# A change to a kernel

A Trainium2 kernel in raw Bass. Each change is traced through the code before it is run; then its result is given, and at the end why.

## The inputs

From the reference program:

~~~python
kernel_name = 'mk_adj_resnorm_d2_adj_r2_a21315'
_drawn_inputs = setup_inputs
def setup_inputs(seed: int=0):
    np.random.seed(seed)
    _w = jnp.asarray
    def _rec_inputs():
        import jax
        import jax.numpy as jnp
        _gk = jax.random.key(seed)
        x = -0.000929 + 1 * jax.random.normal(jax.random.fold_in(_gk, 1), (4096, 128), jnp.float32)
        _a = jax.random.bernoulli(jax.random.fold_in(_gk, 2), 0.000976562, (4096, 4096))
        _af = _a.astype(jnp.float32)
        adj = _af
        return (x, adj)
    x, adj = _rec_inputs()
    def _L0_gnn_setup():
        import jax, jax.numpy as jnp
        import numpy as np
        N, D = (4096, 128)
        EDGE_PROB = 0.005
        COS_EPS = 1e-08
        key = jax.random.key(seed)
        kx, ka = jax.random.split(key)
        x = jax.random.normal(kx, (N, D), dtype=jnp.float32)
        adj = (jax.random.uniform(ka, (N, N)) < EDGE_PROB).astype(jnp.float32)
        return {'t': jnp.float32(0.0), 'x': x, 'adj': adj, 'alpha': jnp.float32(0.5), 'beta': jnp.float32(1.0)}
    _L0_gnn_all = _L0_gnn_setup()
    _L0_gnn_in = {k: v for k, v in _L0_gnn_all.items() if k in ('t', 'alpha', 'beta')}
    del _L0_gnn_all
    def _L1_gnn_setup():
        import jax, jax.numpy as jnp
        import numpy as np
        N = 8192
        IN_DIM = 128
        OUT_DIM = 128
        key = jax.random.key(seed)
        k1, k2, k3 = jax.random.split(key, 3)
        X = jax.random.normal(k1, (N, IN_DIM), dtype=jnp.float32)
        adjm = jax.random.uniform(k2, (N, N), dtype=jnp.float32)
        stdv = float(np.sqrt(2.0 / (IN_DIM + OUT_DIM)))
        weights = jax.random.uniform(k3, (IN_DIM, OUT_DIM), dtype=jnp.float32, minval=-stdv, maxval=stdv)
        return {'X': X, 'adjm': adjm, 'weights': weights}
    _L1_gnn_all = _L1_gnn_setup()
    _L1_gnn_in = {k: v for k, v in _L1_gnn_all.items() if k in ('weights',)}
    del _L1_gnn_all
    return {'x': x, 'adj': adj, 'L0_gnn_t': _L0_gnn_in['t'], 'L0_gnn_alpha': _L0_gnn_in['alpha'], 'L0_gnn_beta': _L0_gnn_in['beta'], 'L1_gnn_weights': _L1_gnn_in['weights']}
def setup_inputs(seed=0):
    import zlib
    import numpy as np
    out = dict(_drawn_inputs(seed))
    spreads = {}
    factors = {}
    for name, (base, spread) in spreads.items():
        noise = np.random.default_rng([zlib.crc32(name.encode()), seed]).standard_normal(out[name].shape)
        drawn = base * np.exp(spread * noise) if base else spread * noise
        out[name] = jnp.asarray(drawn.astype(out[name].dtype))
    for name, factor in factors.items():
        out[name] = (out[name] * factor).astype(out[name].dtype)
    return out
~~~

## The kernel

This version passes the check below. Parts that the changes do not touch are left out, as marked.

~~~python
from contextlib import ExitStack
import concourse.bass as bass
from concourse import mybir
ALU = mybir.AluOpType
ACT = mybir.ActivationFunctionType
AX = mybir.AxisListType
F32 = mybir.dt.float32
F16 = mybir.dt.float16
F8 = mybir.dt.float8e4
U8 = mybir.dt.uint8
U32 = mybir.dt.uint32
I32 = mybir.dt.int32
P = 128
K = 4
BANK = 512
BYTE_ONE = 64
BYTE_F8 = 2.0
XN_SCALE = 64.0
# ... lines 19 to 23 left out
LOWEST = -3.0e38
def two_layer_gnn(nc, x, adj, alpha, beta, weights, out):
    N, D = x.shape
    R = N // P
    B = R // K
    CH = 1024
    C = N // CH
    TC = CH // P
    H = N // BANK
    TH = BANK // P
    LAG = 3
    G = 4
    assert D == P and C == 4 and H == 8 and R == 32 and B == 8
    with ExitStack() as ctx:
        def sb(name, shape, dt):
            return ctx.enter_context(nc.sbuf_tensor(name, shape, dt))
        def psum(name, shape, dt):
# ... lines 41 to 71 stand in the diff
        rpow2 = col[:, 20:22]
        std = col[:, 22:24]
        sign_beta, top = c(24), c(25)
        table_loads = [c(26), c(27), c(28)]
        rstd = sb("rstd", [P, 2], F32)
        ps_s = psum("ps_s", [P, 2, BANK], F32)
        ps_e = psum("ps_e", [P, 4, BANK], F32)
        ps_acc = psum("ps_acc", [P, BANK], F32)
        ps_at = psum("ps_at", [P, BANK], F32)
        x_loaded = [sem(f"x_loaded{q}") for q in range(C)]
# ... lines 82 to 89 stand in the diff
        norms2_done = sem("norms2_done")
# ... lines 91 to 93 left out
        xn_done = [sem(f"xn_done{q}") for q in range(C)]
# ... lines 95 to 100 left out
        top_done = sem("top_done")
# ... lines 102 to 108 left out
        x_scaled = sem("x_scaled")
        x_hi = sem("x_hi")
        x_lo = sem("x_lo")
        u_init = sem("u_init")
        cast_done = sem("cast_done")
        pack_step = sem("pack_step")
        packed_done = sem("packed_done")
        adj_turned = sem("adj_turned")
        adj_stored = sem("adj_stored")
        s_done = sem("s_done")
        scores_done = sem("scores_done")
        max_done = sem("max_done")
        exp_done = sem("exp_done")
        e_turned = sem("e_turned")
        e_hi = sem("e_hi")
        e_lo = sem("e_lo")
# ... lines 125 to 128 left out
        deg_done = sem("deg_done")
        deg_root = sem("deg_root")
# ... lines 131 to 133 left out
        y_lo = sem("y_lo")
        staged = sem("staged")
# ... lines 136 to 152 left out
        x_v = x.rearrange("(b p k) d -> p b (k d)", p=P, k=K)
# ... lines 154 to 209 stand in the diff
                sp.wait_ge(out_done, b * K + K)
                sp.dma_start(out_v[b], u_b[:, b, :]).then_inc(out_stored, 16)
            for part, r in ((slice(0, 3 * D), R - 1), (slice(3 * D, 4 * D), R)):
                sp.wait_ge(out_done, r)
                sp.dma_start(out_v[B - 1, :, part], u_b[:, B - 1, part]).then_inc(out_stored, 16)
            sp.wait_ge(out_stored, 16 * (B + 1))
        @block.gpsimd
        def _(pool):
            nc.gpsimd.memset(ones2, 1.0)
            nc.gpsimd.memset(ident[:, :], 0.0).then_inc(ident_zero, 1)
            pool.wait_ge(ident_zero, 1)
            nc.gpsimd.affine_select(out=ident[:, :], in_=ident[:, :], compare_op=ALU.not_equal, fill=1.0, base=0,
                                    pattern=[[-1, P]], channel_multiplier=1).then_inc(ident_done, 1)
# ... lines 223 to 229 stand in the diff
                if not first:
                    pool.wait_ge(s_done, r * H - H)
                nc.gpsimd.tensor_tensor(xn_signed[:, q, :, :], xn_parts[:, :, bass.ds(r * P, P)],
                                        sign_beta.unsqueeze(2).to_broadcast([P, 2, P]), ALU.mult).then_inc(signed, 1)
# ... lines 234 to 247 stand in the diff
            pool.wait_ge(sign_done, 1)
            pool.wait_ge(xnt_lo, 1)
            sign_block(0, 0, first=True)
# ... lines 251 to 301 stand in the diff
                act.wait_ge(norms2_done, q + 1)
                nc.scalar.activation(norm[:, q * TC:(q + 1) * TC], norm[:, q * TC:(q + 1) * TC], ACT.Sqrt,
                                     scale=1.0 / (XN_SCALE * XN_SCALE)).then_inc(root_done, 1)
# ... lines 305 to 312 stand in the diff
            squares(0)
# ... lines 314 to 321 left out
            for g in range(H):
                act.wait_ge(xnt_turned, g + 1)
                nc.scalar.activation(xn_parts[:, 0, g * BANK:(g + 1) * BANK], ps_e[:, g % 4, :],
                                     ACT.Copy).then_inc(xnt_hi, 1)
                if g % 2 == 1:
                    cast((g // 2 + 1) // C, (g // 2 + 1) // C, (g // 2 + 1) % C, first=True)
            act.wait_ge(small_loaded, 32)
# ... lines 329 to 381 stand in the diff
            def turned_out(r, n):
                act.wait_ge(x1_done, r + 1)
                nc.scalar.activation(u[:, r, :], x1_now[:, n, :], ACT.Copy).then_inc(x1_kept, 1)
                act.wait_ge(x1_turned, r + 1)
                nc.scalar.activation(x1t[:, n % 2, :], ps_s[:, n % 2, 0:P], ACT.Copy).then_inc(x1t_done, 1)
            def xw_high(r, n):
                act.wait_ge(xw_done, r + 1)
                nc.scalar.activation(x_parts[:, r, 0:D], xw_ps[n % 2][:, 0:P], ACT.Copy,
                                     scale=w_up).then_inc(xw_hi, 1)
            def step(r, n, lag):
                if lag >= 5:
                    xw_high(r - 5, (n + 3) % G)
                if lag >= 4:
                    turned_out(r - 4, n)
                root(r, n % 2, 0)
# ... lines 397 to 418 left out
        def _(dve):
# ... lines 420 to 427 left out
            link(nc.vector.tensor_scalar(sign_beta, beta_c, 0.0, 2.0, ALU.is_ge, ALU.mult))
            link(nc.vector.tensor_scalar(sign_beta, sign_beta, -1.0, None, ALU.add))
            nc.vector.tensor_scalar(abs_beta, beta_c, sign_beta, None, ALU.mult).then_inc(sign_done, 1)
            def norms2(q):
# ... lines 432 to 438 stand in the diff
            def rnorm(q):
                dve.wait_ge(root_done, q + 1)
                nc.vector.reciprocal(norm_r[:, q * TC:(q + 1) * TC], norm[:, q * TC:(q + 1) * TC]).then_inc(rnorm_done, 1)
# ... lines 442 to 448 stand in the diff
                dve.wait_ge(xnt_hi, g + 1)
                nc.vector.tensor_tensor(xn_parts[:, 1, g * BANK:(g + 1) * BANK], ps_e[:, g % 4, :],
                                        xn_parts[:, 0, g * BANK:(g + 1) * BANK], ALU.subtract).then_inc(xnt_lo, 1)
# ... lines 452 to 475 left out
            link(nc.vector.tensor_scalar(pow2, ps_at[:, 2 * P:2 * P + 2], 1e-30, 1e30, ALU.max, ALU.min))
            link(nc.vector.tensor_scalar(pow2.bitcast(I32), pow2.bitcast(I32), 0x7F800000, None, ALU.bitwise_and))
            link(nc.vector.reciprocal(rpow2, pow2))
            nc.vector.tensor_scalar(x_up, rpow2[:, 0:1], X_SCALE / XN_SCALE, None, ALU.mult).then_inc(scales_done, 1)
# ... lines 480 to 508 stand in the diff
                                               eT_parts[:, h % 4, 0, :], ALU.mult, ALU.subtract).then_inc(e_lo, 1)
            def attn_add(r):
                dve.wait_ge(attn_part, r * H + H)
                dve.wait_ge(total_done, 3 * r + 3)
                nc.vector.scalar_tensor_tensor(u[:, r, :], ps_acc[:, 0:D], gain, u[:, r, :],
                                               ALU.mult, ALU.add).then_inc(u_half, 1)
# ... lines 515 to 524 stand in the diff
                else:
                    dve.wait_ge(total_done, 3 * r + 2)
                    ins = nc.vector.tensor_scalar(gain, r_total, attn_scale, None, ALU.mult)
# ... lines 528 to 534 stand in the diff
            nc.vector.tensor_scalar(u_scale, pow2[:, 0:1], sigma, -XN_SCALE / X_SCALE,
                                    ALU.mult, ALU.mult).then_inc(sigma_done, 1)
            link(nc.vector.tensor_scalar(w_up, rpow2[:, 1:2], W_SCALE, None, ALU.mult))
            link(nc.vector.tensor_scalar(w_down, pow2[:, 1:2], 1.0 / (W_SCALE * BYTE_F8), None, ALU.mult))
# ... lines 539 to 549 stand in the diff
                        nc.vector.tensor_scalar(dis[:, :], dis[:, :], 1.0 / BYTE_ONE, 1.0,
                                                ALU.mult, ALU.max).then_inc(deg_done, 1)
                    if degrees and h == 4:
                        dve.wait_ge(deg_root, 1)
# ... lines 554 to 602 stand in the diff
                dve.wait_ge(bn_done, r + (base + 1))
                nc.vector.bn_aggr(mv[:, q, :], stats[:, :]).wait_op(sign_done, 1, "sem-ge").then_inc(var_done, 1)
            def head0(r, n):
                nc.vector.scalar_tensor_tensor(u[:, r, :], ps_e[:, n, 0:D], dis_out[:, bass.ds(r, 1)], u[:, r, :],
# ... lines 607 to 619 left out
            def normalise(r, n, base, wait=True):
# ... lines 621 to 627 left out
                nc.vector.tensor_scalar(x1_now[:, n, :] if base == 0 else u[:, r, :], u[:, r, :],
                                        mean[q], rstd[:, q:q + 1], ALU.subtract,
                                        ALU.mult).then_inc(x1_done if base == 0 else out_done, 1)
            def xw_low(r, n):
# ... lines 632 to 655 stand in the diff
            dve.wait_ge(x1_kept, R)
# ... lines 657 to 673 stand in the diff
            pe.wait_ge(ident_done, 1)
# ... lines 675 to 678 left out
            for g in range(H):
                if g >= 4:
                    keep_busy(3)
                pe.wait_ge(xn_done[g // 2], 1)
                if g >= 4:
# ... lines 684 to 690 stand in the diff
                    pe.wait_ge(great_done, 1)
                    nc.tensor.transpose(ps_at[0:2, 0:P], great, ident[:, :]).then_inc(great_turned, 1)
                if g == 6:
# ... lines 694 to 707 stand in the diff
                    pe.wait_ge(xnt_lo, max(h + 1, 6) if h >= 2 else h + 1)
                if h == 0:
                    pe.wait_ge(signed, r + 1)
                if start and h in (4, 5):
                    pe.wait_ge(scores_done, h - 3)
                elif not start:
                    pe.wait_ge(scores_done, r * H + (h - 1))
                o = h * BANK
                for part, other in ((0, 0), (0, 1), (1, 0)):
# ... lines 717 to 730 stand in the diff
                pe.wait_ge(e_lo, r * H + (h + 1))
                if h == 0 and not start:
                    pe.wait_ge(attn_read, r)
                if start and h % 2 == 0:
                    pe.wait_ge(x_lo, h // 2 + 1)
                for n in range(TH):
                    t = TH * h + n
                    nc.tensor.matmul(ps_acc[:, 0:2 * D], eT_parts[:, h % 4, 0, n * P:(n + 1) * P], x_parts[:, t, :],
                                     start=(t == 0), stop=(t == R - 1), skip_group_check=True)
# ... lines 740 to 773 stand in the diff
                                        start=(t == 0), stop=(t == R - 1))
            def turn_x1(r, n):
                pe.wait_ge(x1_done, r + 1)
                nc.tensor.transpose(ps_s[:, n % 2, 0:P], x1_now[:, n, :], ident[:, :]).then_inc(x1_turned, 1)
            def x1_w(r, n):
                pe.wait_ge(x1t_done, r + 1)
# ... lines 780 to 789 stand in the diff
                        turn_x1(r - G, n)
                ins.then_inc(rows_done, 1)
                if layer == 0:
                    x1_w(r - G, n)
            y_tiles = [y_parts[:, t, :, :] for t in range(R)]
# ... lines 795 to 804 stand in the diff
                for n in range(G):
                    whole_row(r + n, n, y_tiles, 0)
            def first_tiles(r, moments):
                for t in range(R - 2 * G):
# ... lines 809 to 823 stand in the diff
            last_tiles(0)
# ... lines 825 to 847 left out
~~~

## The check

Each version is built for the chip and then run in the instruction-level simulator with its race detector on. The run must end, and the outputs must be finite and agree with the reference within bounds. A version can fail by a data race, a semaphore race, a deadlock, NaN or inf, wrong values, a read of memory that it has not written, or a refusal by the build. The simulator fills memory that was never written with NaN and refuses most reads of bytes that still belong to an earlier tile.

## Change 1, to the kernel above

~~~diff
--- before.py
+++ after.py
@@ -41,31 +41,34 @@
             return ctx.enter_context(nc.psum_tensor(name, shape, dt))
         def sem(name):
             return ctx.enter_context(nc.semaphore(name))
-        adjT = sb("adjT", [P, R, B, P], U32)
-        land = sb("land", [P, 2, CH], F32)
+        packT = sb("packT", [P, R, CH // K], U32)
+        stage = sb("stage", [P, G, N // K], U32)
+        land = sb("land", [P, C, CH], F32)
+        x_keep = sb("x_keep", [P, R, D], F32)
         adj_bytes = sb("adj_bytes", [P, 2, N], U8)
         x_parts = sb("x_parts", [P, R, 2 * D], F16)
         xn_parts = sb("xn_parts", [P, 2, N], F16)
         xn_signed = sb("xn_signed", [P, 2, 2, P], F16)
-        scores = sb("scores", [P, N], F32)
+        scores = sb("scores", [P, 2, N], F32)
         u = sb("u", [P, R, D], F32)
         eT_parts = sb("eT_parts", [P, 4, 2, BANK], F16)
         ident = sb("ident", [P, P], F32)
-        col = sb("col", [P, 29], F32)
-        packed = sb("packed", [P, CH // K], U32)
+        col = sb("col", [P, 30], F32)
+        packed = sb("packed", [P, 2, CH // K], U32)
         norm = sb("norm", [P, R], F32)
         norm_r = sb("norm_r", [P, R], F32)
         deg = sb("deg", [P, C, R], F32)
         dis = sb("dis", [P, R], F32)
         dis_out = sb("dis_out", [P, R], F32)
-        cmax = sb("cmax", [P, H], F32)
-        csum = sb("csum", [P, C], F32)
+        cmax = sb("cmax", [P, 2, H], F32)
+        csum = sb("csum", [P, 2, C], F32)
         stats = sb("stats", [P, 6], F32)
         mv = sb("mv", [P, 2, 2], F32)
         def c(n):
             return col[:, n:n + 1]
         alpha_c, beta_c, e_alpha, sigma, u_scale, abs_beta = (c(n) for n in range(6))
-        neg_max, total, r_total, gain = (c(n) for n in range(6, 10))
+        neg_max = [c(6), c(29)]
+        total, r_total, gain = (c(n) for n in range(7, 10))
         attn_scale, x_up, dif_scale, w_up, w_down, eps_c = (c(n) for n in range(10, 16))
         great = col[:, 16:18]
         pow2 = col[:, 18:20]
@@ -82,8 +85,7 @@
         small_loaded = sem("small_loaded")
         eps_set = sem("eps_set")
         w_loaded = sem("w_loaded")
-        land_full = [sem("land_full0"), sem("land_full1")]
-        x_again = [sem(f"x_again{q}") for q in range(C)]
+        land_full = [sem(f"land_full{i}") for i in range(C)]
         ident_zero = sem("ident_zero")
         ident_done = sem("ident_done")
         squares_done = sem("squares_done")
@@ -154,56 +156,45 @@
         out_v = out.rearrange("(b p k) d -> b p (k d)", p=P, k=K)
         adj_v = adj.rearrange("(b p k) j -> b k p j", p=P, k=K)
         u_b = u[:, :, :].rearrange("p (b k) d -> p b (k d)", k=K)
-        x_again_at = ([land[:, q, :].rearrange("p (r d) -> p r d", d=D) for q in range(2)]
-                      + [adj_bytes[:, q, :].bitcast(F32).rearrange("p (r d) -> p r d", d=D) for q in range(2)])
+        x_b = x_keep[:, :, :].rearrange("p (b k) d -> p b (k d)", k=K)
         y_parts = xn_parts[:, :, :].rearrange("p a (r d) -> p r a d", d=D)
-        x1t = scores[:, 0:2 * P].rearrange("p (a d) -> p a d", d=P)
-        x1_now = scores[:, 2 * P:6 * P].rearrange("p (a d) -> p a d", d=P)
-        wts = scores[:, 6 * P:7 * P]
-        summed = scores[:, 7 * P:9 * P].rearrange("p (a d) -> p a d", d=P)
+        late = scores[:, 0, :]
+        x1t = late[:, 0:2 * P].rearrange("p (a d) -> p a d", d=P)
+        x1_now = late[:, 2 * P:6 * P].rearrange("p (a d) -> p a d", d=P)
+        wts = late[:, 6 * P:7 * P]
+        summed = late[:, 7 * P:9 * P].rearrange("p (a d) -> p a d", d=P)
+        early = scores[:, 1, :]
         xw_ps = [ps_acc, ps_at]
         wts_early = eT_parts[:, 0, 0, 0:2 * P].bitcast(F32)
         ones2 = eT_parts[0:2, 1, 1, 0:2 * P].bitcast(F32)
         mean = [mv[:, q, 0:1] for q in range(2)]
         var = [mv[:, q, 1:2] for q in range(2)]
         words = [adj_bytes[:, q, :].bitcast(U32).rearrange("p (i w) -> p i w", i=C) for q in range(2)]
-        packed_f = packed[:, :].bitcast(F32)
-        stage = [adj_bytes[:, q, :].bitcast(U32) for q in range(2)]
-        stage8 = [adj_bytes[:, q, :].bitcast(F8).rearrange("p (b i k) -> p b i k", b=B, k=K) for q in range(2)]
-        adjT8 = [adjT[:, r, :, :].rearrange("p b i -> p (b i)").bitcast(F8)
-                 .rearrange("p (b i k) -> p b i k", b=B, k=K) for r in range(G)]
-        adjT_rows = adjT[:, :, :, :].rearrange("p r b i -> p r (b i)")
+        packed_f = [packed[:, q, :].bitcast(F32) for q in range(2)]
+        stage8 = [stage[:, n, :].bitcast(F8).rearrange("p (b i k) -> p b i k", b=B, k=K) for n in range(G)]
         def score_bank(h, start):
             return ps_e[:, h - 2 if h < 4 else h - 4, :] if start and h % 4 >= 2 else ps_s[:, h % 2, :]
         block = ctx.enter_context(nc.Block())
         @block.sync
         def _(sp):
-            sp.dma_start(u_b[:, 0:2, :], x_v[:, 0:2, :]).then_inc(x_loaded[0], 16)
+            sp.dma_start(x_b[:, 0:2, :], x_v[:, 0:2, :]).then_inc(x_loaded[0], 16)
             sp.dma_start(alpha_c, alpha.rearrange("(a o) -> a o", o=1).to_broadcast([P, 1])).then_inc(small_loaded, 16)
             sp.dma_start(beta_c, beta.rearrange("(a o) -> a o", o=1).to_broadcast([P, 1])).then_inc(small_loaded, 16)
             for q in range(1, C):
-                sp.dma_start(u_b[:, 2 * q:2 * q + 2, :], x_v[:, 2 * q:2 * q + 2, :]).then_inc(x_loaded[q], 16)
+                sp.dma_start(x_b[:, 2 * q:2 * q + 2, :], x_v[:, 2 * q:2 * q + 2, :]).then_inc(x_loaded[q], 16)
             sp.dma_start(wts_early, weights).then_inc(w_loaded, 16)
             def land_piece(b, k, i):
-                sp.dma_start(land[:, i % 2, :], adj_v[b, k, :, i * CH:(i + 1) * CH]).then_inc(land_full[i % 2], 16)
+                sp.dma_start(land[:, i, :], adj_v[b, k, :, i * CH:(i + 1) * CH]).then_inc(land_full[i], 16)
             for k in range(K):
                 for i in range(C):
-                    if k * C + i >= 2:
-                        sp.wait_ge(cast_done, k * C + (i - 1))
+                    if k >= 1:
+                        sp.wait_ge(cast_done, (k - 1) * C + i + 1)
                     land_piece(0, k, i)
             with sp.Fori(1, B) as b:
                 for k in range(K):
                     for i in range(C):
-                        sp.wait_ge(cast_done, b * (K * C) + (k * C + i - 1))
+                        sp.wait_ge(cast_done, b * (K * C) + ((k - 1) * C + i + 1))
                         land_piece(b, k, i)
-            for q in range(C):
-                if q < 2:
-                    sp.wait_ge(cast_done, C * R - 1 + q)
-                else:
-                    sp.wait_ge(scores_done, (R - 3 + q) * H)
-                    sp.wait_ge(packed_done, R - 3 + q)
-                sp.dma_start(x_again_at[q].rearrange("p (b k) d -> p b (k d)", b=2),
-                             x_v[:, 2 * q:2 * q + 2, :]).then_inc(x_again[q], 16)
             sp.wait_ge(e_turned, R * H)
             sp.dma_start(wts, weights).then_inc(w_loaded, 16)
             with sp.Fori(0, B - 1) as b:
@@ -223,7 +214,7 @@
             def unit_rows(q):
                 pool.wait_ge(rnorm_done, q + 1)
                 nc.gpsimd.tensor_tensor(
-                    scores[:, q * CH:(q + 1) * CH].rearrange("p (r d) -> p r d", d=D), u[:, q * TC:(q + 1) * TC, :],
+                    early[:, q * CH:(q + 1) * CH].rearrange("p (r d) -> p r d", d=D), x_keep[:, q * TC:(q + 1) * TC, :],
                     norm_r[:, q * TC:(q + 1) * TC].unsqueeze(2).to_broadcast([P, TC, D]),
                     ALU.mult).then_inc(xn_done[q], 1)
             def sign_block(r, q, first=False):
@@ -234,14 +225,14 @@
             def pack(r, q, first=False):
                 pool.wait_ge(cast_done, r * C + C)
                 if not first:
-                    pool.wait_ge(adj_turned, r)
-                nc.gpsimd.tensor_tensor(packed[:, :], words[q][:, 0, :], words[q][:, 1, :],
+                    pool.wait_ge(adj_turned, r - 1)
+                nc.gpsimd.tensor_tensor(packed[:, q, :], words[q][:, 0, :], words[q][:, 1, :],
                                         ALU.add).then_inc(pack_step, 1)
                 pool.wait_ge(pack_step, 2 * r + 1)
-                nc.gpsimd.tensor_tensor(packed[:, :], packed[:, :], words[q][:, 2, :],
+                nc.gpsimd.tensor_tensor(packed[:, q, :], packed[:, q, :], words[q][:, 2, :],
                                         ALU.add).then_inc(pack_step, 1)
                 pool.wait_ge(pack_step, 2 * r + 2)
-                nc.gpsimd.tensor_tensor(packed[:, :], packed[:, :], words[q][:, 3, :],
+                nc.gpsimd.tensor_tensor(packed[:, q, :], packed[:, q, :], words[q][:, 3, :],
                                         ALU.add).then_inc(packed_done, 1)
             unit_rows(1)
             unit_rows(3)
@@ -251,51 +242,51 @@
             sign_block(1, 1, first=True)
             pool.wait_ge(scales_done, 1)
             for q in range(C):
-                x_q, x_both = u[:, q * TC:(q + 1) * TC, :], x_parts[:, q * TC:(q + 1) * TC, :]
-                pool.wait_ge(xn_done[q], 1)
-                nc.gpsimd.tensor_scalar(x_q, x_q, x_up, 1.0, ALU.mult, ALU.mult).then_inc(x_scaled, 1)
+                x_q, u_q = x_keep[:, q * TC:(q + 1) * TC, :], u[:, q * TC:(q + 1) * TC, :]
+                x_both = x_parts[:, q * TC:(q + 1) * TC, :]
+                nc.gpsimd.tensor_scalar(u_q, x_q, x_up, 1.0, ALU.mult, ALU.mult).then_inc(x_scaled, 1)
+                nc.gpsimd.tensor_scalar(x_both[:, :, 0:D], x_q, x_up, 1.0, ALU.mult, ALU.mult).then_inc(x_hi, 1)
                 pool.wait_ge(x_scaled, q + 1)
-                nc.gpsimd.tensor_scalar(x_both[:, :, 0:D], x_q, 1.0, 1.0, ALU.mult, ALU.mult).then_inc(x_hi, 1)
                 pool.wait_ge(x_hi, q + 1)
-                nc.gpsimd.tensor_tensor(x_both[:, :, D:2 * D], x_q, x_both[:, :, 0:D], ALU.subtract).then_inc(x_lo, 1)
+                nc.gpsimd.tensor_tensor(x_both[:, :, D:2 * D], u_q, x_both[:, :, 0:D], ALU.subtract).then_inc(x_lo, 1)
                 if q == 0:
                     pack(0, 0, first=True)
-            sign_block(2, 0)
-            pack(1, 1)
+                if q == 1:
+                    sign_block(2, 0)
+            pack(1, 1, first=True)
             pool.wait_ge(sigma_done, 1)
             for q in range(C):
                 pool.wait_ge(x_lo, q + 1)
                 v = u[:, q * TC:(q + 1) * TC, :].rearrange("p r d -> p (r d)")
                 nc.gpsimd.tensor_scalar(v, v, u_scale, 1.0, ALU.mult, ALU.mult).then_inc(u_init, 1)
             with pool.Fori(2, R - 3, 2) as r:
+                sign_block(r + 1, 1)
                 pack(r, 0)
-                sign_block(r + 1, 1)
+                sign_block(r + 2, 0)
                 pack(r + 1, 1)
-                sign_block(r + 2, 0)
+            sign_block(R - 1, 1)
             pack(R - 2, 0)
-            sign_block(R - 1, 1)
             pack(R - 1, 1)
             pool.wait_ge(dis_done, 1)
+            pool.wait_ge(s_done, R * H)
             for q in range(C):
-                pool.wait_ge(x_again[q], 16)
-                y_q = x_again_at[q]
+                y_q = x_keep[:, q * TC:(q + 1) * TC, :]
                 nc.gpsimd.tensor_tensor(y_q, y_q, norm_r[:, q * TC:(q + 1) * TC].unsqueeze(2).to_broadcast([P, TC, D]),
                                         ALU.mult).then_inc(y_done, 1)
                 pool.wait_ge(y_done, q + 1)
-                pool.wait_ge(s_done, (R - 1) * H + 2 * q + 2)
                 nc.gpsimd.tensor_scalar(y_parts[:, q * TC:(q + 1) * TC, 0, :], y_q, 1.0, 1.0,
                                         ALU.mult, ALU.mult).then_inc(y_hi, 1)
         @block.scalar
         def _(act):
             def squares(q):
                 act.wait_ge(x_loaded[q], 16)
-                nc.scalar.activation(scores[:, q * CH:(q + 1) * CH],
-                                     u[:, q * TC:(q + 1) * TC, :].rearrange("p r d -> p (r d)"),
+                nc.scalar.activation(early[:, q * CH:(q + 1) * CH],
+                                     x_keep[:, q * TC:(q + 1) * TC, :].rearrange("p r d -> p (r d)"),
                                      ACT.Square).then_inc(squares_done, 1)
             def block_squares(q):
                 act.wait_ge(x_loaded[q], 16)
                 for r in range(q * TC, (q + 1) * TC):
-                    ins = nc.scalar.activation(scores[:, r * P:(r + 1) * P], u[:, r, :], ACT.Square,
+                    ins = nc.scalar.activation(early[:, r * P:(r + 1) * P], x_keep[:, r, :], ACT.Square,
                                                accum_out=norm[:, r:r + 1])
                 ins.then_inc(squares_done, 1)
             def norm_root(q):
@@ -305,8 +296,8 @@
             def cast(r, q, i, first=False):
                 if not first:
                     act.wait_ge(packed_done, r - 1)
-                act.wait_ge(land_full[i % 2], r * 32 + 16 * (i // 2 + 1))
-                nc.scalar.activation(adj_bytes[:, q, i * CH:(i + 1) * CH], land[:, i % 2, :], ACT.Copy,
+                act.wait_ge(land_full[i], r * 16 + 16)
+                nc.scalar.activation(adj_bytes[:, q, i * CH:(i + 1) * CH], land[:, i, :], ACT.Copy,
                                      scale=float(BYTE_ONE >> i), accum_out=deg[:, i, bass.ds(r, 1)]).then_inc(cast_done, 1)
             act.wait_ge(eps_set, 1)
             nc.scalar.activation(table_loads[0], eps_c, ACT.Sqrt)
@@ -329,53 +320,50 @@
             nc.scalar.activation(e_alpha, alpha_c, ACT.Exp, scale=-1.0).then_inc(alpha_exp, 1)
             act.wait_ge(scales_done, 1)
             cast(1, 1, 1, first=True)
-            cast(1, 1, 2, first=True)
-            def exps(r, i):
+            def exps(r, q, i):
                 if i == 0:
                     act.wait_ge(max_done, r + 1)
-                nc.scalar.activation(scores[:, i * CH:(i + 1) * CH], scores[:, i * CH:(i + 1) * CH], ACT.Exp,
-                                     bias=neg_max, scale=abs_beta, accum_out=csum[:, i:i + 1]).then_inc(exp_done, 1)
-            def e_high(r, h, start):
+                piece = scores[:, q, i * CH:(i + 1) * CH]
+                nc.scalar.activation(piece, piece, ACT.Exp, bias=neg_max[q], scale=abs_beta,
+                                     accum_out=csum[:, q, i:i + 1]).then_inc(exp_done, 1)
+            def e_high(r, h, start=False):
                 act.wait_ge(e_turned, r * H + (h + 1))
                 if not (start and h < 4):
                     act.wait_ge(attn_part, r * H + (h - 3))
                 nc.scalar.activation(eT_parts[:, h % 4, 0, :], ps_e[:, h % 4, :], ACT.Copy,
                                      scale=E_SCALE).then_inc(e_hi, 1)
             def row(r, q, start=False):
-                casts = (4, 5, 6, 7) if start else (3, 4, 6, 7)
-                exps(r, 0)
-                exps(r, 1)
-                for h in range(H):
-                    if start and h == 2:
-                        cast(1, 1, 3, first=True)
+                for h in range(C):
                     e_high(r, h, start)
-                    if h == 1:
-                        exps(r, 2)
-                    if h == 2:
-                        exps(r, 3)
-                    if h in casts:
-                        cast(r + 2, q, casts.index(h))
-            def late_row(r, q):
-                exps(r, 0)
-                exps(r, 1)
-                for h in range(H):
-                    e_high(r, h, False)
-                    if h == 1:
-                        exps(r, 2)
-                    if h == 2:
-                        exps(r, 3)
-                    if r == R - 2 and h == 3:
-                        act.wait_ge(deg_done, 1)
-                        nc.scalar.activation(dis[:, :], dis[:, :], ACT.Sqrt).then_inc(deg_root, 1)
-                    if h == H - 2:
-                        nc.scalar.activation(table_loads[1 + q], eps_c, ACT.Sqrt if q else ACT.Exp)
+                    cast(r + 2, q, h)
+                for h in range(C, H):
+                    e_high(r, h, start)
+                    exps(r + 1, 1 - q, h - C)
+            exps(0, 0, 0)
+            cast(1, 1, 2, first=True)
+            exps(0, 0, 1)
+            exps(0, 0, 2)
+            cast(1, 1, 3, first=True)
+            exps(0, 0, 3)
             row(0, 0, start=True)
             row(1, 1)
             with act.Fori(2, R - 3, 2) as r:
                 row(r, 0)
                 row(r + 1, 1)
-            late_row(R - 2, 0)
-            late_row(R - 1, 1)
+            e_high(R - 2, 0)
+            e_high(R - 2, 1)
+            e_high(R - 2, 2)
+            act.wait_ge(deg_done, 1)
+            nc.scalar.activation(dis[:, :], dis[:, :], ACT.Sqrt).then_inc(deg_root, 1)
+            e_high(R - 2, 3)
+            nc.scalar.activation(table_loads[1], eps_c, ACT.Exp)
+            for h in range(C, H):
+                e_high(R - 2, h)
+                exps(R - 1, 1, h - C)
+            for h in range(H):
+                e_high(R - 1, h)
+                if h == 0:
+                    nc.scalar.activation(table_loads[2], eps_c, ACT.Sqrt)
             def root(r, q, base):
                 act.wait_ge(var_done, r + (base + 1))
                 nc.scalar.activation(std[:, q:q + 1], var[q], ACT.Sqrt, bias=eps_c).then_inc(std_done, 1)
@@ -432,7 +420,7 @@
                 dve.wait_ge(squares_done, q + 1)
                 if q < C - 1:
                     link(nc.vector.tensor_reduce(norm[:, q * TC:(q + 1) * TC],
-                                                 scores[:, q * CH:(q + 1) * CH].rearrange("p (r d) -> p r d", d=D),
+                                                 early[:, q * CH:(q + 1) * CH].rearrange("p (r d) -> p r d", d=D),
                                                  AX.X, ALU.add))
                 nc.vector.tensor_scalar(norm[:, q * TC:(q + 1) * TC], norm[:, q * TC:(q + 1) * TC],
                                         MIN_NORM * MIN_NORM, None, ALU.max).then_inc(norms2_done, 1)
@@ -442,7 +430,7 @@
             def unit_rows(q):
                 dve.wait_ge(rnorm_done, q + 1)
                 nc.vector.tensor_tensor(
-                    scores[:, q * CH:(q + 1) * CH].rearrange("p (r d) -> p r d", d=D), u[:, q * TC:(q + 1) * TC, :],
+                    early[:, q * CH:(q + 1) * CH].rearrange("p (r d) -> p r d", d=D), x_keep[:, q * TC:(q + 1) * TC, :],
                     norm_r[:, q * TC:(q + 1) * TC].unsqueeze(2).to_broadcast([P, TC, D]),
                     ALU.mult).then_inc(xn_done[q], 1)
             def xnt_low(g):
@@ -480,29 +468,26 @@
             dve.wait_ge(scales_done, 1)
             xnt_low(6)
             xnt_low(7)
-            def store_adj(r, i):
-                if i == 0:
-                    dve.wait_ge(adj_turned, r + 1)
-                nc.vector.tensor_scalar(adjT_rows[:, r, i * CH // K:(i + 1) * CH // K],
-                                        ps_at[:, 0:CH // K].bitcast(U32), i, BYTE_ONE * 0x01010101,
-                                        ALU.logical_shift_left, ALU.bitwise_and).then_inc(adj_stored, 1)
+            def store_adj(r):
+                dve.wait_ge(adj_turned, r + 1)
+                nc.vector.tensor_copy(packT[:, r, :], ps_at[:, 0:CH // K].bitcast(U32)).then_inc(adj_stored, 1)
             def mask(r, q, h, start=False):
                 dve.wait_ge(s_done, r * H + (h + 1))
                 if not start:
-                    dve.wait_ge(e_turned, r * H + (h + 1 - H))
+                    dve.wait_ge(e_turned, r * H + (h + 1 - 2 * H))
                 dve.wait_ge(cast_done, r * C + (h // 2 + 1))
                 o = h * BANK
                 nc.vector.tensor_tensor_reduce(
-                    scores[:, o:o + BANK].rearrange("p (k q) -> p k q", k=K),
-                    score_bank(h, start).rearrange("p (k q) -> p k q", k=K),
+                    scores[:, q, o:o + BANK].rearrange("p (k q) -> p k q", k=K),
+                    score_bank(h, r == 0 if start else False).rearrange("p (k q) -> p k q", k=K),
                     adj_bytes[:, q, o:o + BANK].rearrange("p (q k) -> p k q", k=K),
-                    1.0 / (XN_SCALE * XN_SCALE * (BYTE_ONE >> (h // 2))), LOWEST, ALU.mult, ALU.max, cmax[:, h:h + 1]
+                    1.0 / (XN_SCALE * XN_SCALE * (BYTE_ONE >> (h // 2))), LOWEST, ALU.mult, ALU.max, cmax[:, q, h:h + 1]
                 ).wait_op(sign_done, 1, "sem-ge").then_inc(scores_done, 1)
-            def row_max(r):
+            def row_max(r, q):
                 dve.wait_ge(scores_done, r * H + H)
-                nc.vector.tensor_reduce(top, cmax[:, :], AX.X, ALU.max, negate=True).then_inc(top_done, 1)
+                nc.vector.tensor_reduce(top, cmax[:, q, :], AX.X, ALU.max, negate=True).then_inc(top_done, 1)
                 dve.wait_ge(top_done, r + 1)
-                nc.vector.tensor_scalar(neg_max, top, abs_beta, None, ALU.mult).then_inc(max_done, 1)
+                nc.vector.tensor_scalar(neg_max[q], top, abs_beta, None, ALU.mult).then_inc(max_done, 1)
             def e_low(r, h):
                 dve.wait_ge(e_hi, r * H + (h + 1))
                 nc.vector.scalar_tensor_tensor(eT_parts[:, h % 4, 1, :], ps_e[:, h % 4, :], E_SCALE,
@@ -515,10 +500,10 @@
                 dve.wait_ge(u_half, r + 1)
                 nc.vector.scalar_tensor_tensor(u[:, r, :], ps_acc[:, D:2 * D], gain, u[:, r, :],
                                                ALU.mult, ALU.add).then_inc(attn_read, 1)
-            def total_step(r, n):
+            def total_step(r, q, n):
                 if n == 0:
                     dve.wait_ge(exp_done, r * C + C)
-                    ins = nc.vector.tensor_reduce(total, csum[:, :], AX.X, ALU.add)
+                    ins = nc.vector.tensor_reduce(total, csum[:, q, :], AX.X, ALU.add)
                 elif n == 1:
                     dve.wait_ge(total_done, 3 * r + 1)
                     ins = nc.vector.reciprocal(r_total, total)
@@ -528,7 +513,7 @@
                 ins.then_inc(total_done, 1)
             for h in range(H):
                 mask(0, 0, h, start=True)
-            row_max(0)
+            row_max(0, 0)
             dve.wait_ge(alpha_exp, 1)
             link(nc.vector.tensor_scalar(sigma, e_alpha, 1.0, None, ALU.add))
             link(nc.vector.reciprocal(sigma, sigma))
@@ -539,11 +524,11 @@
             link(nc.vector.tensor_scalar(dif_scale, pow2[:, 0:1], XN_SCALE / (X_SCALE * BYTE_F8), None, ALU.mult))
             link(nc.vector.tensor_scalar(attn_scale, pow2[:, 0:1], sigma, XN_SCALE / (X_SCALE * E_SCALE),
                                          ALU.mult, ALU.mult))
+            for h in range(C):
+                mask(1, 1, h, start=True)
             def row(r, q, start=False, second=False, degrees=False):
                 for h in range(H):
                     if degrees and h < C - 1:
-                        if h == 0:
-                            dve.wait_ge(cast_done, C * R)
                         link(nc.vector.scalar_tensor_tensor(dis[:, :], deg[:, h + 1, :], float(2 << h),
                                                             dis[:, :] if h else deg[:, 0, :], ALU.mult, ALU.add))
                     if degrees and h == 2:
@@ -554,49 +539,53 @@
                         link(nc.vector.reciprocal(dis[:, :], dis[:, :]))
                         nc.vector.tensor_scalar(norm_r[:, :], dis[:, :], x_up, None, ALU.mult).then_inc(dis_done, 1)
                         nc.vector.tensor_scalar(dis_out[:, :], dis[:, :], dif_scale, None, ALU.mult).then_inc(dis_done, 1)
-                    if h == 2 and not start:
+                    if h == 3 and not start:
                         if second:
                             dve.wait_ge(u_init, C)
                         attn_add(r - 1)
-                    mask(r + 1, 1 - q, h)
-                    if h == H - 1:
-                        row_max(r + 1)
+                    if h < C:
+                        mask(r + 1, 1 - q, h + C, start)
+                    elif not degrees:
+                        mask(r + 2, q, h - C)
+                    if h == C - 1:
+                        row_max(r + 1, 1 - q)
                     e_low(r, h)
-                    if h >= 4:
-                        store_adj(r, h - 4)
+                    if h == C:
+                        store_adj(r)
                     if h >= 5:
-                        total_step(r, h - 5)
-            def stage_block(r, q):
-                nc.vector.tensor_copy(stage[q], adjT_rows[:, r, :]).then_inc(staged, 1)
+                        total_step(r, q, h - 5)
+            def stage_block(k, r, n):
+                for i in range(C):
+                    nc.vector.tensor_scalar(stage[:, n, i * CH // K:(i + 1) * CH // K], packT[:, r, :], i,
+                                            BYTE_ONE * 0x01010101, ALU.logical_shift_left,
+                                            ALU.bitwise_and).then_inc(staged, 1)
             def y_low(q):
                 dve.wait_ge(y_hi, q + 1)
-                nc.vector.tensor_tensor(y_parts[:, q * TC:(q + 1) * TC, 1, :], x_again_at[q],
+                nc.vector.tensor_tensor(y_parts[:, q * TC:(q + 1) * TC, 1, :], x_keep[:, q * TC:(q + 1) * TC, :],
                                         y_parts[:, q * TC:(q + 1) * TC, 0, :], ALU.subtract).then_inc(y_lo, 1)
             row(0, 0, start=True)
             row(1, 1, second=True)
             with dve.Fori(2, R - 3, 2) as r:
                 row(r, 0)
                 row(r + 1, 1)
+            dve.wait_ge(cast_done, C * R)
             row(R - 2, 0, degrees=True)
-            y_low(0)
+            dve.wait_ge(adj_stored, R - 1)
             for h in range(H):
-                if h == 2:
+                if h == 3:
                     attn_add(R - 2)
-                if h == 3:
-                    y_low(1)
-                if h == 5:
-                    y_low(2)
                 e_low(R - 1, h)
-                if 4 <= h <= 6:
-                    total_step(R - 1, h - 4)
-            y_low(3)
+                if h < C:
+                    stage_block(h, h, h)
+                if h >= C:
+                    y_low(h - C)
+                if h == C:
+                    store_adj(R - 1)
+                if h >= 5:
+                    total_step(R - 1, 1, h - 5)
             attn_add(R - 1)
-            for i in range(C):
-                store_adj(R - 1, i)
-            dve.wait_ge(y_lo, C)
-            stage_block(G, 0)
-            stage_block(G + 1, 1)
             dve.wait_ge(dis_done, 2)
+            dve.wait_ge(adj_stored, R)
             def spread(r, q, base):
                 dve.wait_ge(relu_done if base else sums_read, r + 1)
                 nc.vector.bn_stats(stats[:, :], u[:, r, :]).wait_op(sign_done, 1, "sem-ge").then_inc(bn_done, 1)
@@ -632,24 +621,21 @@
                 dve.wait_ge(xw_hi, r + 1)
                 nc.vector.scalar_tensor_tensor(x_parts[:, r, D:2 * D], xw_ps[n % 2][:, 0:P], w_up,
                                                x_parts[:, r, 0:D], ALU.mult, ALU.subtract).then_inc(xw_lo, 1)
-            def step(r, n, lag, more=True):
+            def step(r, n, lag, ahead):
                 dve.wait_ge(rows_done, r + 1)
-                if lag >= G and more:
-                    stage_block(r + 2, n % 2)
+                stage_block(r + G, ahead, n)
                 head0(r, n)
                 if lag >= 5:
                     xw_low(r - 5, (n + 3) % G)
                 if lag >= 1:
                     normalise(r - 1, (n + 3) % G, 0, lag >= 5)
             for r in range(2 * G):
-                step(r, r % G, r)
+                step(r, r % G, r, r + G)
             with dve.Fori(2 * G, R - 2 * G + 1, G) as r:
                 for n in range(G):
-                    step(r + n, n, 5)
+                    step(r + n, n, 5, r + (n + G))
             for r in range(R - G, R):
-                step(r, r % G, 5, r + 2 < R)
-                if r + 2 >= R:
-                    stage_block(G + r + 2 - R, r % 2)
+                step(r, r % G, 5, r + G - R)
             normalise(R - 1, (R - 1) % G, 0)
             for r in range(R - 5, R):
                 xw_low(r, r % G)
@@ -657,17 +643,17 @@
             def last_step(r, n, more=True, stage_next=True):
                 dve.wait_ge(rows_done, r + (R + 1))
                 if stage_next:
-                    stage_block(r + 2, n % 2)
+                    stage_block(r + G, r + G, n)
                 head1(r, n)
                 if more:
                     normalise(r - 1, (n + 3) % G, R)
             for r in range(G):
-                last_step(r, r, r >= 1, False)
+                last_step(r, r, r >= 1)
             with dve.Fori(G, R - 2 * G + 1, G) as r:
                 for n in range(G):
                     last_step(r + n, n)
             for r in range(R - G, R):
-                last_step(r, r % G, True, r + 2 < R)
+                last_step(r, r % G, True, False)
             normalise(R - 1, (R - 1) % G, R)
         @block.tensor
         def _(pe):
@@ -684,7 +670,7 @@
                     pe.wait_ge(xnt_lo, g - 3)
                 for n in range(TH):
                     t = TH * g + n
-                    ins = nc.tensor.transpose(ps_e[:, g % 4, n * P:(n + 1) * P], scores[:, t * P:(t + 1) * P],
+                    ins = nc.tensor.transpose(ps_e[:, g % 4, n * P:(n + 1) * P], early[:, t * P:(t + 1) * P],
                                               ident[:, :])
                 ins.then_inc(xnt_turned, 1)
                 if g == 5:
@@ -694,14 +680,15 @@
                     pe.wait_ge(great_diag, 1)
                     nc.tensor.matmul(ps_at[:, 2 * P:2 * P + 2], ones2, pow2[0:2, :],
                                      start=True, stop=True).then_inc(great_spread, 1)
-            def turn_adj(r, first=False):
+            def turn_adj(r, q, first=False):
                 if first:
                     pe.wait_ge(scales_done, 1)
                 else:
-                    pe.wait_ge(adj_stored, r * C)
+                    pe.wait_ge(adj_stored, r)
                 pe.wait_ge(packed_done, r + 1)
                 for n in range(CH // K // P):
-                    ins = nc.tensor.transpose(ps_at[:, n * P:(n + 1) * P], packed_f[:, n * P:(n + 1) * P], ident[:, :])
+                    ins = nc.tensor.transpose(ps_at[:, n * P:(n + 1) * P], packed_f[q][:, n * P:(n + 1) * P],
+                                              ident[:, :])
                 ins.then_inc(adj_turned, 1)
             def cosines(r, q, h, start=False):
                 if start:
@@ -717,14 +704,14 @@
                     ins = nc.tensor.matmul(score_bank(h, start), xn_signed[:, q, part, :], xn_parts[:, other, o:o + BANK],
                                            start=(part == 0 and other == 0), stop=(part == 1))
                 ins.then_inc(s_done, 1)
-            def turn_e(r, h, start=False):
+            def turn_e(r, q, h, start=False):
                 if h % 2 == 0:
                     pe.wait_ge(exp_done, r * C + (h // 2 + 1))
                 if not (start and h < 4):
                     pe.wait_ge(e_lo, r * H + (h - 3))
                 for n in range(TH):
                     t = TH * h + n
-                    ins = nc.tensor.transpose(ps_e[:, h % 4, n * P:(n + 1) * P], scores[:, t * P:(t + 1) * P],
+                    ins = nc.tensor.transpose(ps_e[:, h % 4, n * P:(n + 1) * P], scores[:, q, t * P:(t + 1) * P],
                                               ident[:, :])
                 ins.then_inc(e_turned, 1)
             def attend(r, h, start=False):
@@ -740,34 +727,33 @@
                     ins = nc.tensor.matmul(ps_acc[:, 0:D], eT_parts[:, h % 4, 1, n * P:(n + 1) * P],
                                            x_parts[:, t, 0:D], start=False, stop=(t == R - 1), skip_group_check=True)
                 ins.then_inc(attn_part, 1)
-            def row(r, q, start=False, left=2):
+            def row(r, q, start=False, left=2, second=False):
                 for h in range(H):
-                    turn_e(r, h, start)
+                    turn_e(r, q, h, start)
                     if h == 2:
-                        turn_adj(r, start)
+                        turn_adj(r, q, start)
+                    if h < C and left >= 1:
+                        cosines(r + 1, 1 - q, h + C)
+                    elif h >= C and left >= 2:
+                        cosines(r + 2, q, h - C)
                     if h >= LAG:
                         attend(r, h - LAG, start)
-                    elif h == 1 and not start:
-                        attend(r - 1, H - 1)
-                    if left and 1 <= h < H - 1:
-                        cosines(r + 1, 1 - q, h + 1)
-                for h in range(H - LAG, H - 1):
-                    attend(r, h, start)
-                    if left > 1:
-                        cosines(r + 2, q, h - (H - LAG))
+                    elif not start:
+                        attend(r - 1, h + H - LAG, second)
             keep_busy(4)
             for h in range(H):
                 cosines(0, 0, h, start=True)
-            cosines(1, 1, 0)
-            cosines(1, 1, 1)
+            for h in range(C):
+                cosines(1, 1, h)
             row(0, 0, start=True)
-            row(1, 1)
+            row(1, 1, second=True)
             with pe.Fori(2, R - 3, 2) as r:
                 row(r, 0)
                 row(r + 1, 1)
             row(R - 2, 0, left=1)
             row(R - 1, 1, left=0)
-            attend(R - 1, H - 1)
+            for h in range(H - LAG, H):
+                attend(R - 1, h)
             def add_tile(n, lhs, t, y):
                 b, k = t // K, t % K
                 return nc.tensor.matmul(ps_e[:, n, 0:2 * D], lhs[:, b, :, k], y[t],
@@ -780,10 +766,10 @@
                 pe.wait_ge(xw_lo, r + 1)
                 nc.tensor.matmul(xw_ps[n % 2][:, 0:P], x1t[:, n % 2, :], wts, start=True, stop=True).then_inc(xw_done, 1)
             def whole_row(r, n, y, layer):
-                pe.wait_ge(staged, r + (layer * (R - G) - G + 1))
+                pe.wait_ge(staged, r * C + (layer * R * C + C))
                 pe.wait_ge(sums_read, r + (layer * R + 1 - G))
                 for t in range(R):
-                    ins = add_tile(n, stage8[n % 2], t, y)
+                    ins = add_tile(n, stage8[n], t, y)
                     if t == 0:
                         ins.wait_op(ident_done, 1, "sem-ge")
                     if layer == 0 and t == R // 2:
@@ -795,10 +781,11 @@
             xw_tiles = [x_parts[:, t, :] for t in range(R)]
             pe.wait_ge(e_lo, R * H)
             for r in range(G):
+                pe.wait_ge(staged, r * C + C)
                 for t in range(R):
                     if r == 0 and t % TC == 0:
                         pe.wait_ge(y_lo, t // TC + 1)
-                    ins = add_tile(r, adjT8[r], t, y_tiles)
+                    ins = add_tile(r, stage8[r], t, y_tiles)
                 ins.then_inc(rows_done, 1)
             pe.wait_ge(w_loaded, 32)
             with pe.Fori(G, R - G + 1, G) as r:
@@ -809,15 +796,16 @@
                     if r == 0 and t == 0:
                         pe.wait_ge(xw_lo, R - 2 * G + 2)
                     if t == 0:
+                        pe.wait_ge(staged, (R + r) * C + C)
                         pe.wait_ge(sums_read, R - G + r + 1)
-                    add_tile(r, adjT8[r], t, xw_tiles)
+                    add_tile(r, stage8[r], t, xw_tiles)
                     if t in moments:
                         work, n = moments[t]
                         work(R - G + n, n)
             def last_tiles(r):
                 for t in range(R - 2 * G, R):
                     pe.wait_ge(xw_lo, t + 1 + 2)
-                    ins = add_tile(r, adjT8[r], t, xw_tiles)
+                    ins = add_tile(r, stage8[r], t, xw_tiles)
                 ins.then_inc(rows_done, 1)
             first_tiles(0, {2: (turn_x1, 0), 16: (x1_w, 0), 18: (turn_x1, 1)})
             first_tiles(1, {2: (x1_w, 1), 4: (turn_x1, 2), 11: (x1_w, 2), 13: (turn_x1, 3), 20: (x1_w, 3)})
~~~

### Trace

1. Hunks in order.
- Buffers: `adjT` becomes `packT` plus a four-slot `stage`. `land` has four slots, and `x_keep` is new. `scores`, `packed`, `cmax`, `csum` and `neg_max` are doubled.
- Semaphores and views: `land_full` is one per slot and `x_again` goes. The late aliases sit on `scores[:, 0]` and `early` on `scores[:, 1]`.
- Sync queue: x goes to `x_keep`, land waits are new, the reload goes.
- GpSimd: `pack` has two slots; x scaling goes from `x_keep` to `u`; sign and pack change order; y is made in `x_keep`.
- ScalarE: casts by slot; `exps` runs one row ahead.
- VectorE: `store_adj` is one copy, `mask` runs 1.5 rows ahead, `stage_block` does the shift and mask, with new staging distances.
- TensorE: cosines run 1.5 rows ahead, three attends move to the next row, and `staged` counts by four.

2. Space, in bytes per partition: packT 32768, stage 16384, land 16384, x_keep 16384, adj_bytes 8192, x_parts 16384, xn_parts 16384, xn_signed 1024, scores 32768, u 16384, eT_parts 8192, ident 512, packed 2048. This is 183808, plus less than 2 KiB of small tensors. The Trainium skill's SBUF page gives about 208 KiB usable, so it fits. `col` has 30 columns; `c(29)` is in range, and `total, r_total, gain` keep 7 to 9.

3. Landing. Can a DMA overwrite an uncast piece? Piece (r, i) waits `cast_done` at (r-1)*4+i+1. Casts run in order: (0,0..3), (1,0), (1,1), (1,2), (1,3), then row 2. For r=2, i=0 the wait is 5, exactly cast (1,0). In the Fori, b=1, k=0, i=3 waits 16, which is cast (3,3). Each slot has one DMA in flight; `land_full[i]` reaches 16 per row, matching `r * 16 + 16`.

4. `adj_bytes[q]` is overwritten by `cast(r + 2, q, h)`. Its readers are `pack(r)`, covered by `packed_done` r+1, and `mask(r)`. The cast follows `e_high(r, h)`, hence `e_turned`, `exp_done`, and `max_done` r+1, which follows all eight masks of r. Closed.

5. `pack(r, q)` waits `adj_turned, r - 1`: row r-2, the previous user of `packed[q]`, has been turned. Rows 0 and 1 are first uses. `turn_adj(r)` waits `adj_stored, r`, and `store_adj` now increments once per row. The counts agree, and row 31 waits 31.

6. Does `mask` overwrite unturned scores? Row r, bank h waits `e_turned` r*8+h+1-16, which is bank h of row r-2. Row 2, h=0 waits 1. Rows 0 and 1 skip it. Row 1 writes `scores[:, 1]`, formerly `early`; its last readers are the TensorE transposes before `xnt_turned`. ScalarE waits for that before `xnt_hi`, and VectorE has run `xnt_low(7)` on top of it. Ordered.

7. Which PSUM bank does row 1 use? `score_bank(h, r == 0 if start else False)` gives False for r=1, so `ps_s[h % 2]`, as `cosines(1, 1, h)` does without start. Its wait `scores_done` 8+h-1 covers index 8+h-2. Row 0 used `ps_s` for h=0,1,4,5, all inside that count. Later indices run row r+1, banks 4..7, then row r+2, banks 0..3, so alternation holds.

8. Deadlock, first trips. ScalarE: exps(0) needs max_done 1; VectorE gives it before the sigma work. Masks (1,0..3) need cast_done 5 and 6, both issued before exps. TensorE row 0, h=0 to 3, supplies cosines (1,4..7), whose casts (1,2) and (1,3) lie between the exps. At h=4, cosines(2,0) needs `signed` 3. GpSimd's `sign_block(2, 0)` waits s_done 8, already met, and comes before pieces q=2,3 of x. Attend(0,0..4) needs x_lo 1 to 3, which follow without depending on those attends.
Row 1: VectorE h=0..2 runs masks (2,4..6) and e_low(1,0..2). TensorE runs attend(0,5), (0,6), (0,7) at the same h; `second` keeps the x_lo 4 wait at h=6. VectorE h=3 takes attn_part 8, and attend(1,0) at TensorE h=3 waits attn_read 1. cosines(2,7) precedes that attend and needs scores_done 22, mask (2,5), already done. No cycle.

9. Middle trip, r=10. GpSimd: sign 11 (s_done 80), pack 10 (cast_done 44, adj_turned 9), sign 12 (s_done 88), pack 11. Cosines of row 10 end at TensorE row 9, h=3, so s_done 88 is early enough. ScalarE cast(12) waits packed_done 11, which needs only casts of row 10 and turn 8. Closed.

10. Pair buffers. `csum[q]` is rewritten by exps(r+2), after max_done r+3; VectorE's `row_max(r+2)` follows `attn_add(r)`, which waited `total_done` 3r+3. `neg_max[q]` was last read by exps(r), completed before `total_step(r)`. `cmax[q]` is rewritten at h>=4 of row r, after `row_max(r)` and its `top_done` wait. `gain` is written at h=7 of row r and used at h=3 of r+1.

11. x scaling dropped `pool.wait_ge(xn_done[q], 1)`. That wait protected an in-place overwrite; the code now only reads `x_keep`. Is `x_keep` landed? `unit_rows(3)` on GpSimd waits rnorm_done 4, which implies all four squares and x_loaded waits. The result in `u` is read only after `x_scaled` and `x_lo`. The high part is rounded from the same product.

12. Is the U32 `tensor_copy` of packed words lossy? The words carry bits 30 down to 3, wider than 24 bits, and the Trainium skill's VectorE page says integers are converted to fp32. The same page recommends copying bf16 data as INT32 with "same bytes", so a same-dtype 32-bit copy keeps its bits by that statement. The shift and mask is the former instruction with SBUF as source. Piece i holds bit 6-i in each byte; shifted by i it lands on bit 6, and the mask drops the rest. No loss follows from the page.

13. The end of attention. VectorE loop rows are 2..29; row 29 masks (31,0..3), row 30 masks (31,4..7), and `elif not degrees` stops there. TensorE `left=1` and `left=0` agree. `cast_done` 128 is reached in ScalarE row 29. deg_done comes at VectorE h=2, and ScalarE needs only e_high(30,0..2) before it; deg_root is waited at h=4. exps(31) needs max_done 32 from h=3. All are acyclic.
y is built in `x_keep` after dis_done 1 and s_done 256, so `xn_parts` is free. `y_low` at h=4..7 waits on GpSimd, which needs only TensorE row 30 and turn 29.

14. Staging. `stage_block` increments four times; index m completes at 4m+4. Indices: 0..3 in row 31, 4..31 in steps 0..27, 32..35 in steps 28..31, then 36..63 in last_steps 0..27. Layer 0 waits 4r+4; layer 1 waits (32+r)*4+4. Slot n is overwritten only after rows_done r+1 (or r+33), the row using that slot. `adj_stored` 31, then 32, covers `packT`. `k` is unused but harmless.

15. `late` sits on `scores[:, 0]`, last used by row 30; the weight DMA waits e_turned 256. `stage8` has 8*128*4 = 4096 bytes per slot, matching N. Some helper lines are left out and are not changed.

16. No fault stands. The riskiest new access is `stage` being rewritten four rows ahead, closed by `dve.wait_ge(rows_done, r + 1)`; next is the U32 copy, closed by the byte-preserving copy statement. A pass is forecast.

Verdict before the run: it passes the check (chance of passing: 86 in 100).

### Result

The version passed the check. It also gave the right result on a Trainium2 chip.

## Why change 1 passed

A near version failed with a data race:

~~~text
RaceCondition: Single-core race (core 0)
READ(x_parts) without proper synchronization with prior op WRITE(x_parts) which is Pool instruction #27, but this READ is only synchronized with Pool instructions through #25.
Prior Instruction I-293 :  PL TensorScalarPtr out=[dt.float16@x_parts_set+6144:[[8192, 128], [256, 8], [1, 128]]] in=[dt.float32@x_keep_set+3072:[[4096, 128], [1, 1024]], dt.float32@col_set+11:[[30, 128], [1, 1]], 1] op0=AluOpType.mult reverse0=False op1=AluOpType.mult reverse1=False apply_transpose=False is_tensor_scalar_addr=False is_scalar_tensor_tensor=False is_tensor_tensor_scan=False negate_second_output=False  update:S[x_hi]++1
[cut]
~~~

From that version to this one:

~~~diff
--- before.py
+++ after.py
@@ -728,5 +728,5 @@
                                            x_parts[:, t, 0:D], start=False, stop=(t == R - 1), skip_group_check=True)
                 ins.then_inc(attn_part, 1)
-            def row(r, q, start=False, left=2):
+            def row(r, q, start=False, left=2, second=False):
                 for h in range(H):
                     turn_e(r, q, h, start)
@@ -740,5 +740,5 @@
                         attend(r, h - LAG, start)
                     elif not start:
-                        attend(r - 1, h + H - LAG)
+                        attend(r - 1, h + H - LAG, second)
             keep_busy(4)
             for h in range(H):
@@ -747,5 +747,5 @@
                 cosines(1, 1, h)
             row(0, 0, start=True)
-            row(1, 1)
+            row(1, 1, second=True)
             with pe.Fori(2, R - 3, 2) as r:
                 row(r, 0)
~~~

The easiest place to break is the attend work that moved a row later. `row` now issues banks 5, 6 and 7 of row 0 inside row 1, through `attend(r - 1, h + H - LAG, second)`. Inside `attend` the wait `pe.wait_ge(x_lo, h // 2 + 1)` runs only under `if start and h % 2 == 0`. With `second=True` in `row(1, 1, second=True)`, bank 6 waits `x_lo` 4 before tiles 24 to 31 are read. Later rows need no such wait, because TensorE has already passed it.

The near version called `attend(r - 1, h + H - LAG)` without the flag, so row 0's last TensorE wait was `x_lo` 3, at bank 4. That covers tiles 0 to 23. Its message names a Pool write at `x_parts_set+6144`. A tile takes 256 elements, so this is tile 24, the fourth piece, written with `x_hi`. "Only synchronized with Pool instructions through #25" against #27 fits the missing fourth piece. The reader is not named; likely it is a matmul of `attend(0, 6)`.

The rule comes from the code: a first read of `x_parts` needs the `x_lo` count for its tiles. The message shows the checker enforcing it.

The trace in hindsight. The forecast was right. Step 8 decided it: it states that `second` "keeps the x_lo 4 wait at h=6", which is the wait the near version skips. Step 16 ranked the `stage` rewrite as riskiest instead; that access also closes.

Step 1 is false in "three attends move to the next row": the old `row` already issued bank 7 there through `attend(r - 1, H - 1)`, so only banks 5 and 6 move.

Step 9 is false in "which needs only casts of row 10 and turn 8": on Pool, pack 10 also stands behind `sign_block(r + 1, 1)`, whose wait is `s_done` 80. Cosines of row 9 end in TensorE row 8, so no cycle results.

Step 13 is false in "needs only TensorE row 30 and turn 29": the queue also waits `cast_done` 128 and `dis_done` 1, both met earlier.

The pass settles the doubts about the U32 copy in step 12 and the space in step 2. Step 15 left some helper lines unseen.

To carry over. When work that reads a buffer for the first time moves from the start iteration to the next, check that the flag guarding its first-read wait moves with it, and count the semaphore up to the last piece read.
